# A change to a kernel

A Trainium2 kernel in raw Bass for eight cores. Each change is traced through the code before it is run; then its result is given, and at the end why.

## The inputs

The reference program's inputs, by name, type and shape, before any split over the cores:

~~~text
L0_attn_x: float32 [8, 2048, 1024]
L0_attn_Wq: float32 [1024, 1024]
L0_attn_Wk: float32 [1024, 1024]
L0_attn_Wv: float32 [1024, 1024]
L0_attn_Wo: float32 [1024, 1024]
L0_ffn_W1: float32 [4096, 1024]
L0_ffn_b1: float32 [4096]
L0_ffn_W2: float32 [1024, 4096]
L0_ffn_b2: float32 [1024]
L1_attn_Wq: float32 [1024, 1024]
L1_attn_bq: float32 [1024]
L1_attn_Wk: float32 [1024, 1024]
L1_attn_bk: float32 [1024]
L1_attn_Wv: float32 [1024, 1024]
L1_attn_bv: float32 [1024]
L1_attn_Wo: float32 [1024, 1024]
L1_attn_bo: float32 [1024]
L1_attn_U: float32 [64, 32]
L1_attn_V: float32 [64, 32]
L1_ffn_router_w: float32 [8, 1024]
L1_ffn_w_gate: float32 [8, 1024, 4096]
L1_ffn_w_up: float32 [8, 1024, 4096]
L1_ffn_w_down: float32 [8, 4096, 1024]
~~~

## The kernel

This version passes the check below. Parts that the changes do not touch are left out, as marked.

~~~python
import contextlib
import numpy as np
import concourse.bass as bass
import concourse.mybir as mybir
from concourse.bass_utils import run_bass_kernel_spmd
from concourse.bass_core_rust import IndirectOffsetOnAxis
F32 = mybir.dt.float32
BF16 = mybir.dt.bfloat16
I32 = mybir.dt.int32
AF = mybir.ActivationFunctionType
ALU = mybir.AluOpType
AX = mybir.AxisListType
N_CORES = 8
D, T, H, HD, R, FF, NE = 1024, 2048, 16, 64, 32, 4096, 8
DC, KC, FC = D // 128, T // 128, FF // 128
TH = T // 2
LN_EPS = 1e-5
NZERO = 16
class Prog:
    def __init__(self, nc, stack):
        self.nc, self.stack = nc, stack
        sb = lambda name, shape, dt: stack.enter_context(nc.sbuf_tensor(name, shape, dt))
        self.psum = stack.enter_context(nc.psum_tensor("ps", [128, 4096], F32))
        self.ident = sb("ident", [128, 128], F32)
        self.identb = sb("identb", [128, 128], BF16)
        self.ones_row = sb("ones_row", [1, 512], BF16)
# ... lines 27 to 30 left out
        self.ustrictb = sb("ustrictb", [128, 128], BF16)
        self.eps = sb("eps", [128, 1], F32)
        self.onesb = sb("onesb", [128, 128], BF16)
# ... lines 34 to 40 left out
        self.casts, self.zeros = 0, 0
        self.zeroed, self.dispatched = one("xg_zeroed"), one("xg_dispatched")
        self.ring = [one(f"ring_landed{i}") for i in range(RING)]
# ... lines 44 to 47 left out
    def sbuf(self, name, shape, dt):
        self.nbuf += 1
        return self.nc.sbuf_tensor(f"{name}_{self.nbuf}", shape, dt)
# ... lines 51 to 57 left out
                def _(g):
                    for a, b in zip(cut, cut[1:]):
                        g.sem_clear(range(nums[a], nums[b - 1] + 1))
# ... lines 61 to 64 left out
    def bank(self, b, w=512, p=128, p0=0):
        return self.psum[p0:p0 + p, b * 512:b * 512 + w]
# ... lines 67 to 93 left out
def layernorm(k, x_tm, xln, weights=(), nb=8):
# ... lines 95 to 102 left out
        def _(q):
            for tc in range(KC):
                b = tc % nb
                if tc >= nb:
                    q.wait_ge(nm, tc - nb + 1)
                q.dma_start(out=xi[:, b * D:(b + 1) * D], in_=x_tm[tc * 128:(tc + 1) * 128, :]).then_inc(ld[b], 16)
        @block.gpsimd
        def _(g):
            for dst, src in weights:
                g.dma_start(out=dst.rearrange("p (c n) -> p c n", c=DC),
                            in_=src.rearrange("(c p) n -> p c n", p=128)).then_inc(k.cast_landed, 16)
                k.casts += 1
        @block.vector
        def _(v):
            def stats(tc):
                b = tc % nb
                v.wait_ge(ld[b], 16 * (tc // nb + 1))
                if tc >= nb:
                    v.wait_ge(ag, tc - nb + 1)
                v.bn_stats(stt[:, b * 12:b * 12 + 6], xi[:, b * D:b * D + 512])
                v.bn_stats(stt[:, b * 12 + 6:b * 12 + 12], xi[:, b * D + 512:b * D + 1024]).then_inc(st, 1)
            def aggregate(tc):
                b = tc % nb
                v.wait_ge(st, tc + 1)
                if tc >= nb:
                    v.wait_ge(nm, tc - nb + 1)
                v.bn_aggr(mv[:, 2 * b:2 * b + 2], stt[:, b * 12:b * 12 + 12]).then_inc(ag, 1)
            def inverse(tc):
                b = tc % nb
                v.wait_ge(sq, tc + 1)
                v.reciprocal(rstd[:, b:b + 1], mv[:, 2 * b + 1:2 * b + 2]).then_inc(rs, 1)
            def normalise(tc):
                b = tc % nb
                v.wait_ge(rs, tc + 1)
                if tc >= 2:
                    v.wait_ge(tr, tc - 1)
                v.tensor_scalar(xn[:, (tc % 2) * D:(tc % 2) * D + D], xi[:, b * D:(b + 1) * D], mv[:, 2 * b:2 * b + 1],
                                rstd[:, b:b + 1], ALU.subtract, ALU.mult).then_inc(nm, 1)
# ... lines 141 to 150 left out
        def _(pe):
            for tc in range(KC):
                pe.wait_ge(nm, tc + 1)
                if tc >= 2:
                    pe.wait_ge(ev, tc - 1)
                for dc in range(DC):
                    o = (tc % 2) * D + dc * 128
                    m = pe.transpose(k.bankb(6 + tc % 2, 1024)[:, dc * 128:dc * 128 + 128], xn[:, o:o + 128], k.identb[:, :])
                m.then_inc(tr, 1)
# ... lines 160 to 179 left out
    part = {m: m - m // 3 for m in range(n_all // 2) if m % 3 < 2}
    with k.sbuf("qkv_w", [128, 6 * 1024], F32) as w, k.sbuf("qkv_abs", [128, 1024], BF16) as ab, nc.Block() as block:
        @block.sync
        def _(s):
            for i in range(64):
                if i >= 6:
                    s.wait_ge((sumv, suma)[i % 2], i // 2 - 2)
                s.dma_start(out=w[:, i % 6 * 1024:i % 6 * 1024 + 1024],
                            in_=views[i // 32][:, i % 32 * 1024:i % 32 * 1024 + 1024]).then_inc(ld[i % 6], 16)
# ... lines 189 to 237 left out
def attention(k, q, kk, v, y, P, causal, scale, zero, weights=(), prefetch=None):
    nc = k.nc
    w = 128 // P
    sc, ex, msk, av, cp, rc, zr = k.sems("at_scores", "at_exp", "at_mask", "at_av", "at_copied", "at_recip", "at_zero")
    items = [(g, qi) for g in range(H // P) for qi in range(4)]
    groups, width, diag = [], [], []
    if causal:
        for i, (g, qi) in enumerate(items):
# ... lines 246 to 255 left out
        every = [(i, j, kc, 0) for i in range(len(items)) for kc in range(KC) for j in range(P)]
# ... lines 257 to 260 left out
    ng = len(groups)
    lag = 3 if causal else 2
    nr = lag + 2
    segs = [sorted({e[0] for e, o in gr}) for gr in groups]
    nseg = [sum(len(s) for s in segs[:n]) for n in range(ng + 1)]
    ndiag = [sum(diag[:n]) for n in range(ng + 1)]
    last = {i: n for n in range(ng) for i in segs[n]}
# ... lines 268 to 272 left out
        def _(s):
            s.wait_ge(zr, 1)
            rows = zero.rearrange("(p a) d -> p a d", p=128)
            n = rows.shape[1] // NZERO
            for i in range(NZERO):
                s.dma_start(out=rows[:, i * n:(i + 1) * n, :],
                            in_=zrow[:, :].unsqueeze(1).to_broadcast([128, n, D])).then_inc(k.zeroed, 16)
            k.zeros += NZERO
            s.wait_ge(k.zeroed, 16 * k.zeros)
        @block.gpsimd
        def _(g):
            g.memset(zrow[:, :], 0.0).then_inc(zr, 1)
            for dst, src in weights:
                g.dma_start(out=dst.rearrange("p (c n) -> p c n", c=DC),
                            in_=src.rearrange("(c p) n -> p c n", p=128)).then_inc(k.cast_landed, 16)
                k.casts += 1
            if prefetch is not None:
                prefetch(g)
# ... lines 291 to 327 left out
        def _(s):
            for n in range(ng):
                s.wait_ge(sc, n + 1)
                if n >= nr:
                    s.wait_ge(av, nseg[n - nr + 1])
                s.activation(p[:, (n % nr) * 1536:(n % nr) * 1536 + width[n]],
                             k.psum[:, (n % 2) * 1536:(n % 2) * 1536 + width[n]], AF.Exp, scale=scale).then_inc(ex, 1)
# ... lines 335 to 360 left out
def out_proj_residual(k, w, y, nd, x_in, x_out, bias=None):
    nc = k.nc
    ld0, ld1, ld2, ld3, st0, st1, st2, st3, mm, add = k.sems(
        "op_x0", "op_x1", "op_x2", "op_x3", "op_st0", "op_st1", "op_st2", "op_st3", "op_mm", "op_add")
    ld, st = (ld0, ld1, ld2, ld3), (st0, st1, st2, st3)
# ... lines 366 to 398 left out
        def _(v):
            for tc in range(KC):
                v.wait_ge(mm, tc + 1)
                v.wait_ge(ld[tc % 4], 16 * (tc // 4 + 1))
                xt = xi[:, (tc % 4) * D:(tc % 4) * D + D]
                v.tensor_add(xt, k.psum[:, (tc % 2) * 1024:(tc % 2) * 1024 + 1024], xt).then_inc(add, 1)
def l0_attention(k, x_in, x_out, W, xg, w1, w2):
    with contextlib.ExitStack() as es:
        sb = lambda name, n: es.enter_context(k.sbuf(name, [128, n], BF16))
        xln, q, kk, v = sb("a_xln", DC * T), sb("a_q", DC * T), sb("a_k", DC * T), sb("a_v", KC * D)
# ... lines 409 to 415 left out
def l0_ffn(k, x_in, x_out, W):
    nc = k.nc
    in0, in1, in2, in3, rs0, rs1, st0, st1, sca, scm, sts, agg, sqr, rsd, low, til, tr, ev, lb, mm, ge, ym, ad = k.sems(
        "f_in0", "f_in1", "f_in2", "f_in3", "f_res0", "f_res1", "f_st0", "f_st1", "f_scale", "f_scale_mm", "f_stats", "f_aggr", "f_sqrt", "f_rstd", "f_low", "f_tile", "f_tr", "f_evac",
        "f_b1", "f_mm", "f_gelu", "f_ymm", "f_add")
    ind, rsl, sto = (in0, in1, in2, in3), (rs0, rs1), (st0, st1)
    k.casts += 1
    items = [("x", 0, t) for t in range(4)] + [("w", i, 0) for i in range(64)] + [("x", c, t) for c in (1, 2, 3) for t in range(4)]
    x_item = {it[1:]: i for i, it in enumerate(items) if it[0] == "x"}
    with contextlib.ExitStack() as es:
        sb = lambda name, shape, dt: es.enter_context(k.sbuf(name, shape, dt))
        w1t, w2t = sb("f_w1t", [128, DC * FF], BF16), sb("f_w2t", [128, FC * D], BF16)
        h, xln = sb("f_h", [128, FC * 512], BF16), sb("f_xln", [128, 2 * DC * 512], BF16)
# ... lines 429 to 431 left out
        stt, mv, rstd = sb("f_stt", [128, 4 * 12], F32), sb("f_mv", [128, 8], F32), sb("f_rstd", [128, 4], F32)
        tot, row = sb("f_tot", [128, 2], F32), sb("f_row", [1, 4], F32)
        block = es.enter_context(nc.Block())
        w1v, w2v = w1t.rearrange("p (c n) -> p c n", c=DC), w2t.rearrange("p (c n) -> p c n", c=FC)
        xv = xln.rearrange("p (b c t) -> p b c t", b=2, c=DC)
        var = mv.rearrange("p (t s) -> p t s", s=2)[:, :, 1]
# ... lines 438 to 445 left out
        def place(i):
            kind, a, t = items[i]
            if kind == "x":
                return xv[:, a % 2, :, t * 128:t * 128 + 128]
            if a < 32:
                return w1v[:, :, a * 128:(a + 1) * 128]
            r, c = divmod(a - 32, 4)
            return w2v[:, c * 8:c * 8 + 8, r * 128:(r + 1) * 128]
# ... lines 454 to 491 left out
        def _(g):
            g.dma_start(out=b2[0:1, :], in_=W["b2"].rearrange("(a d) -> a d", a=1)).then_inc(k.cast_landed, 16)
# ... lines 494 to 543 left out
            def normalise(c, t):
                i = x_item[c, t]
                if i >= 2:
                    v.wait_ge(tr, i - 1)
                v.tensor_scalar(made(i), staged(i), mv[:, 2 * t:2 * t + 1], rstd[:, t:t + 1], ALU.subtract, ALU.mult).then_inc(til, 1)
# ... lines 549 to 635 left out
        def _(s):
            def roots(c):
# ... lines 638 to 656 left out
def fold_low_rank(k, W, wqz, wkz, wvz, woz, bqk, bvz, bo, spare):
    nc = k.nc
    lw, lo, lv, lb = k.fold_landed
    mm, ev, tr, tcp, bm, be = k.sems("fo_mm", "fo_read", "fo_tr", "fo_tr_read", "fo_b_mm", "fo_b_read")
    with contextlib.ExitStack() as es:
        sb = lambda name, n, p=128: es.enter_context(k.sbuf(name, [p, n], BF16))
# ... lines 663 to 665 left out
        block = es.enter_context(nc.Block())
# ... lines 667 to 680 left out
        def _(pe):
# ... lines 682 to 703 left out
            for n in range(16):
                hg, half = divmod(n, 4)[0], n % 2
# ... lines 706 to 722 left out
        def _(s):
            for i in range(DC):
                s.wait_ge(tr, i + 1)
                s.activation(wot[:, i * D:(i + 1) * D], k.bankb(6 + i % 2, 1024), AF.Copy).then_inc(tcp, 1)
        @block.vector
        def _(vec):
# ... lines 729 to 734 left out
            for n in range(16):
                hg, half = divmod(n, 4)[0], n % 2
# ... lines 737 to 746 left out
def low_rank_projections(k, xln, wqz, wkz, wvz, bqk, bvz, zq, zk, zv):
    nc = k.nc
    mm, eva, evv = k.sems("lp_mm", "lp_read_act", "lp_read_dve")
    n_fm = 32
    with nc.Block() as block:
# ... lines 752 to 771 left out
        def target(n):
            if n >= n_fm:
                return zv[:, (n - n_fm) * 512:(n - n_fm) * 512 + 512]
            which, r = divmod(n, 16)
            return (zq, zk)[which][:, r * 512:r * 512 + 512]
        @block.scalar
        def _(s):
            for n in range(1, n_fm + KC, 2):
                s.wait_ge(mm, n + 1)
                if n < n_fm:
                    which, oc = n // 16, (n % 16) // 4
                    s.activation(target(n), k.bank(n % 4), AF.Identity, bias=bqk[:, which * 4 + oc:which * 4 + oc + 1]).then_inc(eva, 1)
                else:
                    s.activation(target(n), k.bank(n % 4), AF.Copy).then_inc(eva, 1)
        @block.vector
        def _(vec):
            for n in range(0, n_fm + KC, 2):
                vec.wait_ge(mm, n + 1)
                if n < n_fm:
                    which, oc = n // 16, (n % 16) // 4
# ... lines 792 to 1009 stand in the diff
    k.nbuf += 1
    label = lambda part, v="": f"tiles{k.nbuf}_{part}{v}"
    def choose(lo, hi):
        if lo == hi:
            eng.br(label("first", lo))
# ... lines 1015 to 1018 left out
        choose(mid + 1, hi)
        nc.enter_bb(label("upto", f"{lo}_{mid}"))
        choose(lo, mid)
    choose(0, CT)
# ... lines 1023 to 1035 left out
def load_slot(k, g, W, ring, s):
# ... lines 1037 to 1043 left out
    g.dma_start(out=weight_slot(ring, s).rearrange("p (c n) -> p c n", c=8), in_=src).then_inc(k.ring[s % RING], 16)
# ... lines 1045 to 1049 left out
def experts(k, W, xg, ye, ntile, ring):
    nc = k.nc
    names = ("x_landed0", "x_landed1", "x_tr", "x_evac", "gu", "silu", "h", "down0", "down1", "y0", "y1", "y0_st", "y1_st")
    hs = k.sems(*[f"ex_{n}_{e}" for n in names for e in range(NE)], "ex_slots_read", "ex_x_done", "ex_y_done", "ex_y_stored")
    xl0, xl1, xtr, xev, gum, sil, hdn, dm0, dm1, yv0, yv1, ys0, ys1 = [hs[i * NE:(i + 1) * NE] for i in range(len(names))]
    rel, xall, yall, yfin = hs[len(names) * NE:]
    xl, dm, yv, ys, wl = (xl0, xl1), (dm0, dm1), (yv0, yv1), (ys0, ys1), k.ring
    with contextlib.ExitStack() as es:
        sb = lambda name, shape, dt: es.enter_context(k.sbuf(name, shape, dt))
# ... lines 1059 to 1064 left out
        block = es.enter_context(nc.Block())
        def group_tiles(g):
            return range(4 * g, min(4 * g + 4, CT))
        tiles = {}
        def counts(name, eng):
            tiles[name] = [eng.value_load(ntile[0:1, e:e + 1]) for e in range(NE + 1)]
            return tiles[name]
# ... lines 1072 to 1079 stand in the diff
            nt = counts("sync", q)
            def load(e, g):
                n = len(group_tiles(g))
                r = e * T + g * 512
                q.dma_start(out=xs[:, 0:n * D].rearrange("p (a n) -> p a n", a=n),
                            in_=xg[r:r + n * 128, :].rearrange("(a p) n -> p a n", p=128)).then_inc(xl[g % 2][e], 16)
# ... lines 1086 to 1092 left out
            for e in range(NE):
# ... lines 1094 to 1099 left out
                for dh in range(2):
                    def store(t):
# ... lines 1102 to 1104 left out
                        q.dma_start(out=ye[r:r + 128, dh * 512:dh * 512 + 512], in_=y[:, o:o + 512]).then_inc(ys[dh][e], 16)
# ... lines 1106 to 1113 left out
        def _(pe):
# ... lines 1115 to 1167 left out
            def down(e, dh):
                s0 = SLOTS * e + GU_SLOTS + 4 * dh
# ... lines 1170 to 1199 left out
        def _(s):
# ... lines 1201 to 1206 left out
            def gates(e):
                def part(vn, fcs):
# ... lines 1209 to 1261 left out
    rel, xl, xtr, xev, gum, sil, hdn, dm, yv, ys = [hs[i * NE:(i + 1) * NE] for i in range(len(names))]
# ... lines 1263 to 1265 left out
        sb = lambda name, shape, dt: es.enter_context(k.sbuf(name, shape, dt))
# ... lines 1267 to 1272 left out
        block = es.enter_context(nc.Block())
# ... lines 1274 to 1383 left out
def combine(k, x_in, out_tm, ye, pidx, cwt):
    nc = k.nc
    names = ("x", "sum", "st")
    hs = k.sems(*[f"co_{n}{b}" for n in names for b in range(4)])
    ldx, ad, st = hs[0:4], hs[4:8], hs[8:12]
    with k.sbuf("co_x", [128, 4 * D], F32) as xi, k.sbuf("co_y", [128, 4 * 2 * D], BF16) as yb, nc.Block() as block:
        @block.sync
        def _(q):
            def load(tc):
                b = tc % 4
                if tc >= 4:
                    q.wait_ge(st[b], 16 * (tc // 4))
                q.dma_start(out=xi[:, b * D:b * D + D], in_=x_in[tc * 128:(tc + 1) * 128, :]).then_inc(ldx[b], 16)
            for tc in range(3):
                load(tc)
            for tc in range(KC):
                b = tc % 4
                q.wait_ge(ad[b], 2 * (tc // 4 + 1))
                q.dma_start(out=out_tm[tc * 128:(tc + 1) * 128, :], in_=xi[:, b * D:b * D + D]).then_inc(st[b], 16)
# ... lines 1403 to 1407 left out
        def _(g):
            rows = g.to_reg(NE * T - 1)
            for tc in range(KC):
# ... lines 1411 to 1413 left out
                for c in range(2):
                    g.indirect_dma_start(yb[:, (2 * b + c) * D:(2 * b + c + 1) * D], None, ye[:, :],
                                         IndirectOffsetOnAxis(pidx[:, c * KC + tc:c * KC + tc + 1], 0),
                                         bounds_check=rows, oob_is_err=False).then_inc(k.gathered[b], 16)
        @block.vector
        def _(v):
            for tc in range(KC):
                b = tc % 4
                xt = xi[:, b * D:b * D + D]
                v.wait_ge(ldx[b], 16 * (tc // 4 + 1))
                v.wait_ge(k.gathered[b], 32 * (tc // 4 + 1))
                v.scalar_tensor_tensor(xt, yb[:, 2 * b * D:2 * b * D + D], cwt[:, tc:tc + 1], xt, ALU.mult, ALU.add).then_inc(ad[b], 1)
                v.wait_ge(ad[b], 2 * (tc // 4) + 1)
                v.scalar_tensor_tensor(xt, yb[:, (2 * b + 1) * D:(2 * b + 2) * D], cwt[:, KC + tc:KC + tc + 1], xt,
                                       ALU.mult, ALU.add).then_inc(ad[b], 1)
def layer1(k, x_in, x_mid, out_tm, Wa, Wf, xg, ye):
    with k.sbuf("m_pidx", [128, 2 * KC], I32) as pidx, k.sbuf("m_cw", [128, 2 * KC], F32) as cwt, \
# ... lines 1431 to 1440 stand in the diff
WSHAPES = {
    "L0_attn_Wq": (D, D), "L0_attn_Wk": (D, D), "L0_attn_Wv": (D, D), "L0_attn_Wo": (D, D),
    "L0_ffn_W1": (FF, D), "L0_ffn_b1": (FF,), "L0_ffn_W2": (D, FF), "L0_ffn_b2": (D,),
    "L1_attn_Wq": (D, D), "L1_attn_bq": (D,), "L1_attn_Wk": (D, D), "L1_attn_bk": (D,),
    "L1_attn_Wv": (D, D), "L1_attn_bv": (D,), "L1_attn_Wo": (D, D), "L1_attn_bo": (D,),
    "L1_attn_U": (HD, R), "L1_attn_V": (HD, R),
# ... lines 1447 to 1449 left out
def build_program():
    nc = bass.Bass("TRN2", target_bir_lowering=False)
    stack = contextlib.ExitStack()
    k = Prog(nc, stack)
    wd = {n: nc.dram_tensor(n, list(s), F32, kind="ExternalInput").ap() for n, s in WSHAPES.items()}
    part = lambda prefix: {n[len(prefix):]: a for n, a in wd.items() if n.startswith(prefix)}
    x0 = nc.dram_tensor("x0", [T, D], F32, kind="ExternalInput").ap()
    out = nc.dram_tensor("out", [T, D], F32, kind="ExternalOutput").ap()
    tokens = lambda name: nc.dram_tensor(name, [T, D], F32, kind="Internal").ap()
    x1, x2, x3 = tokens("x1"), tokens("x2"), tokens("x3")
    xg = nc.dram_tensor("xg", [NE * T, D], BF16, kind="Internal").ap()
    ye = nc.dram_tensor("ye", [NE * T, D], BF16, kind="Internal").ap()
# ... lines 1462 to 1474 left out
~~~

## The check

Each version is built for the chip and then run in the instruction-level simulator with its race detector on. The run must end, and the outputs must be finite and agree with the reference within bounds. A version can fail by a data race, a semaphore race, a deadlock, NaN or inf, wrong values, a read of memory that it has not written, or a refusal by the build. The simulator fills memory that was never written with NaN and refuses most reads of bytes that still belong to an earlier tile.

## Change 1, to the kernel above

~~~diff
--- before.py
+++ after.py
@@ -792,218 +792,351 @@
                     vec.tensor_scalar(target(n), k.bank(n % 4), bqk[:, which * 4 + oc:which * 4 + oc + 1], None, ALU.add).then_inc(evv, 1)
                 else:
                     vec.tensor_copy(target(n), k.bank(n % 4)).then_inc(evv, 1)
-def l1_attention(k, x_in, x_out, W, ye, ring, prefetch):
-    with contextlib.ExitStack() as es:
-        sb = lambda name, n, p=128, dt=BF16: es.enter_context(k.sbuf(name, [p, n], dt))
-        y, zq, zk, zv = sb("b_y", 4 * T), sb("b_zq", 4 * T), sb("b_zk", 4 * T), sb("b_zv", KC * 512)
-        woz, bo = sb("b_woz", 4 * D), sb("b_bo", D, 1)
-        bqk, bvz = sb("b_bqk", 8, 128, F32), sb("b_bvz", 512, 1)
-        wqz, wkz, wvz = [ring[:, i * DC * 512:(i + 1) * DC * 512] for i in range(3)]
-        xln = ring[:, 3 * DC * 512:3 * DC * 512 + DC * T]
-        fold_low_rank(k, W, wqz, wkz, wvz, woz, bqk, bvz, bo, ring[:, 3 * DC * 512:])
-        layernorm(k, x_in, xln, nb=6)
-        low_rank_projections(k, xln, wqz, wkz, wvz, bqk, bvz, zq, zk, zv)
-        attention(k, zq, zk, zv, y, 4, False, float(R) ** -0.5, ye, prefetch=prefetch)
-        out_proj_residual(k, woz, y, 4, x_in, x_out, bias=bo)
-def route(k, x_in, W, xg, pidx, cwt, ntile):
+def attention_and_routing(k, zq, zk, zv, woz, bo, x_in, x_mid, router_w, ring, prefetch, ye, xg, pidx, cwt, ntile):
     nc = k.nc
-    ld0, ld1, ld2, ld3, lw, st, ag, sq, rs, nm, xb, tr, ev, lg, ch, exd, cst, mkd, rkd, pid = k.sems(
-        "ro_x0", "ro_x1", "ro_x2", "ro_x3", "ro_w", "ro_stats", "ro_aggr", "ro_sqrt", "ro_rstd", "ro_norm", "ro_bf16", "ro_tr",
-        "ro_evac", "ro_logits", "ro_chain", "ro_exp", "ro_const", "ro_mask", "ro_rank", "ro_index")
-    ld = (ld0, ld1, ld2, ld3)
+    ld0, ld1, ld2, ld3, st0, st1, st2, st3, lw, sc, ex, av, cp, rc, zr, pst, rel, sts, agg, sqr, rsd, xbs, nrm, ch, exd, mkd, \
+        pid, cst = k.sems(
+            "ar_x0", "ar_x1", "ar_x2", "ar_x3", "ar_st0", "ar_st1", "ar_st2", "ar_st3", "ar_router", "ar_scores", "ar_exp",
+            "ar_av", "ar_copied", "ar_y", "ar_zero", "ar_step", "ar_step_read", "ar_stats", "ar_aggr", "ar_sqrt", "ar_rstd",
+            "ar_xbf16", "ar_norm", "ar_chain", "ar_softmax_exp", "ar_mask", "ar_index", "ar_const")
+    ld, st = (ld0, ld1, ld2, ld3), (st0, st1, st2, st3)
+    P, w, lag, nr, scale = 4, 32, 2, 4, float(R) ** -0.5
+    items = [(g, qi) for qi in range(4) for g in range(4)]
+    every = [(i, j, kc) for i in range(16) for kc in range(KC) for j in range(P)]
+    groups, width = [], []
+    for a in range(0, len(every), 5):
+        five = every[a:a + 5]
+        groups.append([(five[0], 0, 512, 0), (five[1], 0, 512, 512), (five[2], 0, 256, 1024)])
+        groups.append([(five[2], 256, 256, 0)] + [(e, 0, 512, 256 + 512 * b) for b, e in enumerate(five[3:])])
+        width += [1280, 256 + 512 * len(five[3:])]
+    ng = len(groups)
+    segs = [sorted({x[0][0] for x in gr}) for gr in groups]
+    nseg = [sum(len(x) for x in segs[:n]) for n in range(ng + 1)]
+    last = {i: n for n in range(ng) for i in segs[n]}
+    end = ng + lag
+    steps = [("project", t, hf) for t in range(4) for hf in range(2)] + [
+        ("turn", 0, 0), ("turn", 0, 1), ("turn", 1, 0), ("logits", 0, 0), ("turn", 1, 1), ("turn", 2, 0), ("logits", 1, 0),
+        ("turn", 2, 1), ("turn", 3, 0), ("logits", 2, 0), ("turn", 3, 1), ("logits", 3, 0), ("ranks", 0, 0)]
+    S, K = len(steps), 23
+    at = {x: u for u, x in enumerate(steps)}
+    when = {}
+    def plan(n, *what):
+        when.setdefault(n, []).append(what)
+    for c in range(4):
+        done = [last[min(4 * c + 3 + a, 15)] + lag for a in range(3)]
+        n = lambda a, d: done[a] + d if c < 3 else end
+        for u in range(8):
+            plan(n(0, 4 + 2 * u), "step", c, u)
+        plan(n(0, 22), "roots", c)
+        plan(n(1, 1), "normalise", c)
+        for u in range(8, S - 1):
+            plan(n(1, 3 + 15 * (u - 8) // 8), "step", c, u)
+        plan(n(2, 2), "logits_max", c)
+        plan(n(2, 5), "logits_exp", c)
+        plan(n(2, 6), "choose", c)
+        plan(n(2, 14), "step", c, S - 1)
+    def place(c, u):
+        return 7 if c < 3 else (7, 0, 1, 2)[u % 4]
     with contextlib.ExitStack() as es:
         sb = lambda name, shape, dt: es.enter_context(k.sbuf(name, shape, dt))
-        xi, xn = sb("ro_xi", [128, 4 * D], F32), sb("ro_xn", [128, 2 * D], F32)
-        xnb = sb("ro_xnb", [128, KC * D], BF16)
-        xt = sb("ro_xt", [128, 2 * D], F32)
-        stt, mv, rstd = sb("ro_st", [128, 4 * 12], F32), sb("ro_mv", [128, 8], F32), sb("ro_rs", [128, 4], F32)
-        rwt = sb("ro_rwt", [128, DC * NE], F32)
-        ci, cf = sb("ro_ci", [128, 2 * NE], I32), sb("ro_cf", [128, 2 * NE], F32)
-        big = lambda name: sb(name, [128, KC * NE], F32).rearrange("p (t e) -> p t e", e=NE)
-        col = lambda name: sb(name, [128, KC], F32)
-        s0, s1, s2, sel1, sel2 = big("ro_s0"), big("ro_s1"), big("ro_s2"), big("ro_sel1"), big("ro_sel2")
-        c0, m1, m2, i0, rd, pf = col("ro_c0"), col("ro_m1"), col("ro_m2"), col("ro_i0"), col("ro_rd"), col("ro_pf")
-        mk = sb("ro_mk", [128, KC * NE], BF16)
-        cnt = sb("ro_cnt", [128, NE], I32)
+        p, y = sb("ar_p", [128, nr * 1280], BF16), sb("ar_y", [128, 2 * 4 * 512], BF16)
+        raw, inv, zrow = sb("ar_raw", [128, 1024], F32), sb("ar_inv", [128, 512], F32), sb("ar_zrow", [128, D], BF16)
+        stt, mv, rstd = sb("ar_stt", [128, 4 * 12], F32), sb("ar_mv", [128, 8], F32), sb("ar_rstd", [128, 4], F32)
+        rwt = sb("ar_rwt", [128, DC * NE], F32)
+        ci, cf, base = sb("ar_ci", [128, 2 * NE], I32), sb("ar_cf", [128, 2 * NE], F32), sb("ar_base", [128, NE], F32)
+        big = lambda name, dt=F32: sb(name, [128, 4 * NE], dt).rearrange("p (t e) -> p t e", e=NE)
+        col = lambda name: sb(name, [128, 4], F32)
+        lgt, s0, s1, s2, sel1, sel2 = big("ar_lg"), big("ar_s0"), big("ar_s1"), big("ar_s2"), big("ar_sel1"), big("ar_sel2")
+        mk = sb("ar_mk", [128, 4 * NE], BF16)
+        c0, m1, m2, i0, rd, pf = col("ar_c0"), col("ar_m1"), col("ar_m2"), col("ar_i0"), col("ar_rd"), col("ar_pf")
+        cnt = sb("ar_cnt", [128, NE], I32)
         block = es.enter_context(nc.Block())
-        wide = lambda c: c[:, :].unsqueeze(2).to_broadcast([128, KC, NE])
-        each = lambda c: c.unsqueeze(1).to_broadcast([128, KC, NE])
-        logits = k.bank(4, KC * NE).rearrange("p (t e) -> p t e", e=NE)
-        rank = k.bank(5, KC * NE).rearrange("p (t e) -> p t e", e=NE)
+        spare = ring.bitcast(F32)[:, 8 * SLOT // 2:12 * SLOT // 2]
+        x = [spare[:, t * D:(t + 1) * D] for t in range(4)]
+        xt = [spare[:, 4 * D + b * D:4 * D + (b + 1) * D] for b in range(2)]
+        xnb = [ring[:, 11 * SLOT + t * D:11 * SLOT + (t + 1) * D] for t in range(4)]
+        var = mv.rearrange("p (t s) -> p t s", s=2)[:, :, 1]
+        wide = lambda a: a[:, :].unsqueeze(2).to_broadcast([128, 4, NE])
+        each = lambda a: a.unsqueeze(1).to_broadcast([128, 4, NE])
+        row = lambda c, t: slice((4 * c + t) * 128, (4 * c + t) * 128 + 128)
         @block.sync
         def _(q):
             with nc.allow_non_contiguous_dma("router weights by feature"):
                 for dc in range(DC):
                     q.dma_start(out=rwt[:, dc * NE:dc * NE + NE],
-                                in_=W["router_w"][:, dc * 128:dc * 128 + 128].rearrange("e p -> p e")).then_inc(lw, 16)
-            for tc in range(KC):
-                b = tc % 4
-                if tc >= 4:
-                    q.wait_ge(nm, tc - 3)
-                q.dma_start(out=xi[:, b * D:(b + 1) * D], in_=x_in[tc * 128:(tc + 1) * 128, :]).then_inc(ld[b], 16)
+                                in_=router_w[:, dc * 128:dc * 128 + 128].rearrange("e p -> p e")).then_inc(lw, 16)
+            for t in range(4):
+                q.dma_start(out=x[t], in_=x_in[row(0, t), :]).then_inc(ld[t], 16)
+            q.wait_ge(zr, 1)
+            rows = ye.rearrange("(p a) d -> p a d", p=128)
+            n = rows.shape[1] // NZERO
+            for i in range(NZERO):
+                q.dma_start(out=rows[:, i * n:(i + 1) * n, :],
+                            in_=zrow[:, :].unsqueeze(1).to_broadcast([128, n, D])).then_inc(k.zeroed, 16)
+            k.zeros += NZERO
+            for c in range(4):
+                for t in range(4):
+                    q.wait_ge(rel, S * c + 2 * t + 2)
+                    q.dma_start(out=x_mid[row(c, t), :], in_=x[t]).then_inc(st[t], 16)
+                if c < 3:
+                    for t in range(4):
+                        q.wait_ge(pst, S * c + at["turn", t, 1] + 1)
+                        q.dma_start(out=x[t], in_=x_in[row(c + 1, t), :]).then_inc(ld[t], 16)
+            for t in range(4):
+                q.wait_ge(st[t], 16 * 4)
+            q.wait_ge(k.zeroed, 16 * k.zeros)
         @block.gpsimd
         def _(g):
+            g.memset(zrow[:, :], 0.0).then_inc(zr, 1)
             g.iota(ci[:, 0:NE], pattern=[[-1, NE]], base=NE, channel_multiplier=0)
             g.iota(ci[:, NE:2 * NE], pattern=[[T, NE]], base=0, channel_multiplier=0).then_inc(cst, 1)
-            rows = g.to_reg(NE * T - 1)
-            g.wait_ge(pid, 2)
-            g.wait_ge(xb, KC)
-            for tc in range(KC):
-                for c in range(2):
-                    g.indirect_dma_start(xg[:, :], IndirectOffsetOnAxis(pidx[:, c * KC + tc:c * KC + tc + 1], 0),
-                                         xnb[:, tc * D:(tc + 1) * D], None,
-                                         bounds_check=rows, oob_is_err=False).then_inc(k.dispatched, 16)
+            prefetch(g)
+            limit = g.to_reg(NE * T - 1)
+            for c in range(4):
+                g.wait_ge(xbs, 4 * (c + 1))
+                g.wait_ge(pid, 2 * (c + 1))
+                for tc in range(4 * c, 4 * c + 4):
+                    for b in range(2):
+                        g.indirect_dma_start(xg[:, :], IndirectOffsetOnAxis(pidx[:, b * KC + tc:b * KC + tc + 1], 0),
+                                             xnb[tc % 4], None, bounds_check=limit, oob_is_err=False).then_inc(k.dispatched, 16)
             g.wait_ge(k.dispatched, 16 * 2 * KC)
+        @block.tensor
+        def _(pe):
+            def scores(n):
+                if n >= 2:
+                    pe.wait_ge(ex, n - 1)
+                for (i, j, kc), q0, wd, o in groups[n]:
+                    g, qi = items[i]
+                    m = pe.matmul(k.psum[:, (n % 2) * 1280 + o:(n % 2) * 1280 + o + wd],
+                                  zk[j * w:j * w + w, g * T + kc * 128:g * T + kc * 128 + 128],
+                                  zq[j * w:j * w + w, g * T + qi * 512 + q0:g * T + qi * 512 + q0 + wd])
+                m.then_inc(sc, 1)
+            def values(n):
+                pe.wait_ge(ex, n + 1)
+                for i in segs[n]:
+                    part = [a for a in groups[n] if a[0][0] == i]
+                    g, qi = items[i]
+                    if i >= 1 and part[0][0][1:] == (0, 0) and part[0][1] == 0:
+                        pe.wait_ge(cp, 2 * i)
+                    for bank, ones in ((5, False), (6, True)):
+                        for (i_, j, kc), q0, wd, o in part:
+                            lhs = k.onesb[:, 0:w] if ones else zv[:, kc * 512 + (g * P + j) * w:kc * 512 + (g * P + j) * w + w]
+                            m = pe.matmul(k.bank(bank)[j * w:j * w + w, q0:q0 + wd], lhs,
+                                          p[:, (n % nr) * 1280 + o:(n % nr) * 1280 + o + wd],
+                                          start=kc == 0, stop=kc == KC - 1)
+                    m.then_inc(av, 1)
+            def step(c, u):
+                kind, t, hf = steps[u]
+                a = S * c + u
+                bank = place(c, u)
+                if c < 3:
+                    if a >= 1:
+                        pe.wait_ge(rel, a)
+                else:
+                    pe.wait_ge(rel, a - 3 if u >= 3 else S * c)
+                    if u == 0:
+                        pe.wait_ge(ex, ng)
+                if kind == "project":
+                    if u == 0:
+                        pe.wait_ge(rc, 2 * (4 * c + 4))
+                    for g in range(4):
+                        o = (c % 2) * 2048 + g * 512 + t * 128
+                        pe.matmul(k.bank(bank), y[:, o:o + 128], woz[:, g * D + hf * 512:g * D + hf * 512 + 512],
+                                  start=g == 0, stop=False)
+                    m = pe.matmul(k.bank(bank), k.ones_row[0:1, 0:128], bo[0:1, hf * 512:hf * 512 + 512], start=False, stop=True)
+                elif kind == "turn":
+                    pe.wait_ge(nrm, 4 * c + t + 1)
+                    for j in range(4):
+                        m = pe.transpose(k.bank(bank)[:, j * 128:j * 128 + 128],
+                                         x[t][:, hf * 512 + j * 128:hf * 512 + j * 128 + 128], k.ident[:, :])
+                elif kind == "logits":
+                    pe.wait_ge(rel, S * c + at["turn", t, 1] + 1)
+                    if t == 0 and c == 0:
+                        pe.wait_ge(lw, 16 * DC)
+                    for dc in range(DC):
+                        m = pe.matmul(k.bank(bank, NE), xt[t % 2][:, dc * 128:dc * 128 + 128], rwt[:, dc * NE:dc * NE + NE],
+                                      start=dc == 0, stop=dc == DC - 1)
+                else:
+                    pe.wait_ge(mkd, c + 1)
+                    pe.matmul(k.bank(bank, 4 * NE), k.ustrictb[:, :], mk[:, :], start=True, stop=False)
+                    for b in range(3):
+                        pe.matmul(k.bank(bank, 4 * NE)[:, (b + 1) * NE:4 * NE].rearrange("p (t e) -> p t e", e=NE), k.onesb[:, :],
+                                  mk[:, b * NE:b * NE + NE].unsqueeze(1).to_broadcast([128, 3 - b, NE]), start=False, stop=b == 2)
+                    for b in range(4):
+                        m = pe.matmul(k.bank(bank, 5 * NE)[:, 4 * NE:5 * NE], k.onesb[:, :], mk[:, b * NE:b * NE + NE],
+                                      start=b == 0, stop=b == 3)
+                m.then_inc(pst, 1)
+            for n in range(end + 1):
+                if n < ng:
+                    scores(n)
+                if lag <= n < end:
+                    values(n - lag)
+                for kind, *arg in when.get(n, ()):
+                    if kind == "step":
+                        step(*arg)
+        @block.scalar
+        def _(s):
+            for n in range(end + 1):
+                for kind, *arg in when.get(n, ()):
+                    if kind == "roots":
+                        s.wait_ge(agg, 4 * (arg[0] + 1))
+                        s.activation(var, var, AF.Sqrt, bias=k.eps[:, :]).then_inc(sqr, 1)
+                    elif kind == "logits_exp":
+                        s.wait_ge(ch, K * arg[0] + 2)
+                        s.activation(s1, s0, AF.Exp).then_inc(exd, 1)
+                if n < ng:
+                    s.wait_ge(sc, n + 1)
+                    if n >= nr:
+                        s.wait_ge(av, nseg[n - nr + 1])
+                    s.activation(p[:, (n % nr) * 1280:(n % nr) * 1280 + width[n]],
+                                 k.psum[:, (n % 2) * 1280:(n % 2) * 1280 + width[n]], AF.Exp, scale=scale).then_inc(ex, 1)
         @block.vector
         def _(v):
-            def stats(tc):
-                b = tc % 4
-                v.wait_ge(ld[b], 16 * (tc // 4 + 1))
-                if tc >= 4:
-                    v.wait_ge(ag, tc - 3)
-                v.bn_stats(stt[:, b * 12:b * 12 + 6], xi[:, b * D:b * D + 512])
-                v.bn_stats(stt[:, b * 12 + 6:b * 12 + 12], xi[:, b * D + 512:b * D + 1024]).then_inc(st, 1)
-            def aggregate(tc):
-                b = tc % 4
-                v.wait_ge(st, tc + 1)
-                if tc >= 4:
-                    v.wait_ge(nm, tc - 3)
-                v.bn_aggr(mv[:, 2 * b:2 * b + 2], stt[:, b * 12:b * 12 + 12]).then_inc(ag, 1)
-            def inverse(tc):
-                b = tc % 4
-                v.wait_ge(sq, tc + 1)
-                v.reciprocal(rstd[:, b:b + 1], mv[:, 2 * b + 1:2 * b + 2]).then_inc(rs, 1)
-            def normalise(tc):
-                b = tc % 4
-                v.wait_ge(rs, tc + 1)
-                if tc >= 2:
-                    v.wait_ge(tr, tc - 1)
-                    v.wait_ge(xb, tc - 1)
-                v.tensor_scalar(xn[:, (tc % 2) * D:(tc % 2) * D + D], xi[:, b * D:(b + 1) * D], mv[:, 2 * b:2 * b + 1],
-                                rstd[:, b:b + 1], ALU.subtract, ALU.mult).then_inc(nm, 1)
-            for i in range(KC + 3):
-                if i < KC:
-                    stats(i)
-                if 1 <= i <= KC:
-                    aggregate(i - 1)
-                if 2 <= i <= KC + 1:
-                    inverse(i - 2)
-                if i >= 3:
-                    normalise(i - 3)
+            def finish(i, done):
+                g, qi = items[i]
+                v.wait_ge(av, done)
+                if i >= 1:
+                    v.wait_ge(rc, 2 * i)
+                v.tensor_copy(raw[:, 0:512], k.bank(5)).then_inc(cp, 1)
+                v.tensor_copy(raw[:, 512:1024], k.bank(6)).then_inc(cp, 1)
+                v.wait_ge(cp, 2 * i + 2)
+                v.reciprocal(inv[:, :], raw[:, 512:1024]).then_inc(rc, 1)
+                v.wait_ge(rc, 2 * i + 1)
+                o = (qi % 2) * 2048 + g * 512
+                v.tensor_mul(y[:, o:o + 512], raw[:, 0:512], inv[:, :]).then_inc(rc, 1)
+            def take(c, u):
+                kind, t, hf = steps[u]
+                a = S * c + u
+                bank = place(c, u)
+                v.wait_ge(pst, a + 1)
+                if kind == "project":
+                    half = x[t][:, hf * 512:hf * 512 + 512]
+                    v.wait_ge(ld[t], 16 * (c + 1))
+                    v.tensor_add(half, k.bank(bank), half).then_inc(rel, 1)
+                    v.wait_ge(rel, a + 1)
+                    stats = v.bn_stats(stt[:, t * 12 + hf * 6:t * 12 + hf * 6 + 6], half)
+                    if hf:
+                        stats.then_inc(sts, 1)
+                        v.wait_ge(sts, 4 * c + t + 1)
+                        v.bn_aggr(mv[:, 2 * t:2 * t + 2], stt[:, t * 12:t * 12 + 12]).then_inc(agg, 1)
+                elif kind == "turn":
+                    v.tensor_copy(xt[t % 2][:, hf * 512:hf * 512 + 512], k.bank(bank)).then_inc(rel, 1)
+                elif kind == "logits":
+                    v.tensor_copy(lgt[:, t, :], k.bank(bank, NE)).then_inc(rel, 1)
+                else:
+                    rows_of(c, k.bank(bank, 4 * NE).rearrange("p (t e) -> p t e", e=NE), k.bank(bank, 5 * NE)[:, 4 * NE:5 * NE])
+            def normalise(c):
+                v.wait_ge(sqr, c + 1)
+                v.reciprocal(rstd[:, :], var).then_inc(rsd, 1)
+                v.wait_ge(rsd, c + 1)
+                if c >= 1:
+                    v.wait_ge(k.dispatched, 16 * 8 * c)
+                for t in range(4):
+                    v.wait_ge(st[t], 16 * (c + 1))
+                    v.tensor_scalar(xnb[t], x[t], mv[:, 2 * t:2 * t + 1], rstd[:, t:t + 1], ALU.subtract, ALU.mult).then_inc(xbs, 1)
+                    v.tensor_scalar(x[t], x[t], mv[:, 2 * t:2 * t + 1], rstd[:, t:t + 1], ALU.subtract, ALU.mult).then_inc(nrm, 1)
+            def logits_max(c):
+                v.wait_ge(rel, S * c + S - 1)
+                v.reduce_max(c0[:, :], lgt, axis=AX.X).then_inc(ch, 1)
+                v.wait_ge(ch, K * c + 1)
+                v.tensor_sub(s0, lgt, wide(c0)).then_inc(ch, 1)
+            def choose(c):
+                b = K * c
+                v.wait_ge(exd, c + 1)
+                v.reduce_sum(c0[:, :], s1, axis=AX.X).then_inc(ch, 1)
+                v.wait_ge(ch, b + 3)
+                v.reciprocal(rd[:, :], c0[:, :]).then_inc(ch, 1)
+                v.wait_ge(ch, b + 4)
+                v.tensor_mul(s0, s1, wide(rd)).then_inc(ch, 1)
+                v.wait_ge(ch, b + 5)
+                v.reduce_max(m1[:, :], s0, axis=AX.X).then_inc(ch, 1)
+                v.wait_ge(ch, b + 6)
+                v.tensor_tensor(s1, s0, wide(m1), ALU.is_equal).then_inc(ch, 1)
+                v.wait_ge(ch, b + 7)
+                v.tensor_mul(s1, s1, each(cf[:, 0:NE])).then_inc(ch, 1)
+                v.wait_ge(ch, b + 8)
+                v.reduce_max(i0[:, :], s1, axis=AX.X).then_inc(ch, 1)
+                v.wait_ge(ch, b + 9)
+                v.tensor_tensor(sel1, s1, wide(i0), ALU.is_equal).then_inc(ch, 1)
+                v.wait_ge(ch, b + 10)
+                v.scalar_tensor_tensor(s2, sel1, -4.0, s0, ALU.mult, ALU.add).then_inc(ch, 1)
+                v.wait_ge(ch, b + 11)
+                v.reduce_max(m2[:, :], s2, axis=AX.X).then_inc(ch, 1)
+                v.wait_ge(ch, b + 12)
+                v.tensor_tensor(s1, s2, wide(m2), ALU.is_equal).then_inc(ch, 1)
+                v.wait_ge(ch, b + 13)
+                v.tensor_mul(s1, s1, each(cf[:, 0:NE])).then_inc(ch, 1)
+                v.wait_ge(ch, b + 14)
+                v.reduce_max(i0[:, :], s1, axis=AX.X).then_inc(ch, 1)
+                v.wait_ge(ch, b + 15)
+                v.tensor_tensor(sel2, s1, wide(i0), ALU.is_equal).then_inc(ch, 1)
+                v.wait_ge(ch, b + 16)
+                v.tensor_add(mk.rearrange("p (t e) -> p t e", e=NE), sel1, sel2).then_inc(mkd, 1)
+                v.tensor_add(rd[:, :], m1[:, :], m2[:, :]).then_inc(ch, 1)
+                v.wait_ge(ch, b + 17)
+                v.reciprocal(c0[:, :], rd[:, :]).then_inc(ch, 1)
+                v.wait_ge(ch, b + 18)
+                v.tensor_mul(cwt[:, 4 * c:4 * c + 4], m1[:, :], c0[:, :])
+                v.tensor_mul(cwt[:, KC + 4 * c:KC + 4 * c + 4], m2[:, :], c0[:, :])
+            def rows_of(c, rank, count):
+                b = K * c
+                v.tensor_add(s0, rank, each(base[:, :])).then_inc(ch, 1)
+                v.wait_ge(ch, b + 19)
+                v.tensor_add(base[:, :], count, base[:, :]).then_inc(rel, 1)
+                v.tensor_mul(s1, s0, sel1).then_inc(ch, 1)
+                v.tensor_mul(s2, s0, sel2).then_inc(ch, 1)
+                v.wait_ge(ch, b + 20)
+                v.reduce_sum(pf[:, :], s1, axis=AX.X).then_inc(ch, 1)
+                v.wait_ge(ch, b + 21)
+                v.reduce_sum(i0[:, :], s2, axis=AX.X).then_inc(ch, 1)
+                v.wait_ge(ch, b + 22)
+                v.tensor_copy(pidx[:, 4 * c:4 * c + 4], pf[:, :]).then_inc(pid, 1)
+                v.wait_ge(ch, b + 23)
+                v.tensor_copy(pidx[:, KC + 4 * c:KC + 4 * c + 4], i0[:, :]).then_inc(pid, 1)
             v.wait_ge(cst, 1)
-            v.tensor_copy(cf[:, :], ci[:, :]).then_inc(ch, 1)
-            v.wait_ge(lg, KC)
-            v.reduce_max(c0[:, :], logits, axis=AX.X).then_inc(ch, 1)
-            v.wait_ge(ch, 2)
-            v.tensor_sub(s0, logits, wide(c0)).then_inc(ch, 1)
-            v.wait_ge(exd, 1)
-            v.reduce_sum(c0[:, :], s1, axis=AX.X).then_inc(ch, 1)
-            v.wait_ge(ch, 4)
-            v.reciprocal(rd[:, :], c0[:, :]).then_inc(ch, 1)
-            v.wait_ge(ch, 5)
-            v.tensor_mul(s0, s1, wide(rd)).then_inc(ch, 1)
-            v.wait_ge(ch, 6)
-            v.reduce_max(m1[:, :], s0, axis=AX.X).then_inc(ch, 1)
-            v.wait_ge(ch, 7)
-            v.tensor_tensor(s1, s0, wide(m1), ALU.is_equal).then_inc(ch, 1)
-            v.wait_ge(ch, 8)
-            v.tensor_mul(s1, s1, each(cf[:, 0:NE])).then_inc(ch, 1)
-            v.wait_ge(ch, 9)
-            v.reduce_max(i0[:, :], s1, axis=AX.X).then_inc(ch, 1)
-            v.wait_ge(ch, 10)
-            v.tensor_tensor(sel1, s1, wide(i0), ALU.is_equal).then_inc(ch, 1)
-            v.wait_ge(ch, 11)
-            v.scalar_tensor_tensor(s2, sel1, -4.0, s0, ALU.mult, ALU.add).then_inc(ch, 1)
-            v.wait_ge(ch, 12)
-            v.reduce_max(m2[:, :], s2, axis=AX.X).then_inc(ch, 1)
-            v.wait_ge(ch, 13)
-            v.tensor_tensor(s1, s2, wide(m2), ALU.is_equal).then_inc(ch, 1)
-            v.wait_ge(ch, 14)
-            v.tensor_mul(s1, s1, each(cf[:, 0:NE])).then_inc(ch, 1)
-            v.wait_ge(ch, 15)
-            v.reduce_max(i0[:, :], s1, axis=AX.X).then_inc(ch, 1)
-            v.wait_ge(ch, 16)
-            v.tensor_tensor(sel2, s1, wide(i0), ALU.is_equal).then_inc(ch, 1)
-            v.wait_ge(ch, 17)
-            v.tensor_add(mk.rearrange("p (t e) -> p t e", e=NE), sel1, sel2).then_inc(mkd, 1)
-            v.tensor_add(rd[:, :], m1[:, :], m2[:, :]).then_inc(ch, 1)
-            v.wait_ge(ch, 18)
-            v.reciprocal(c0[:, :], rd[:, :]).then_inc(ch, 1)
-            v.wait_ge(ch, 19)
-            v.tensor_mul(cwt[:, 0:KC], m1[:, :], c0[:, :])
-            v.tensor_mul(cwt[:, KC:2 * KC], m2[:, :], c0[:, :])
-            v.wait_ge(rkd, 1)
-            v.tensor_add(s0, rank, each(cf[:, NE:2 * NE])).then_inc(ch, 1)
-            v.tensor_scalar_add(cnt[:, :], k.bank(6, NE), 127.0).then_inc(ch, 1)
-            v.wait_ge(ch, 21)
-            v.tensor_single_scalar(ntile[:, 0:NE], cnt[:, :], 7, ALU.arith_shift_right).then_inc(ch, 1)
-            v.tensor_mul(s1, s0, sel1).then_inc(ch, 1)
-            v.tensor_mul(s2, s0, sel2).then_inc(ch, 1)
-            v.wait_ge(ch, 23)
-            v.reduce_sum(pf[:, :], s1, axis=AX.X).then_inc(ch, 1)
-            v.wait_ge(ch, 24)
-            v.reduce_sum(i0[:, :], s2, axis=AX.X).then_inc(ch, 1)
+            v.tensor_copy(cf[:, :], ci[:, :])
+            v.tensor_copy(base[:, :], ci[:, NE:2 * NE]).then_inc(cst, 1)
+            v.wait_ge(cst, 2)
+            for n in range(end + 1):
+                if lag <= n < end:
+                    for a, i in enumerate(segs[n - lag]):
+                        if last[i] == n - lag:
+                            finish(i, nseg[n - lag] + a + 1)
+                for kind, *arg in when.get(n, ()):
+                    if kind == "step":
+                        take(*arg)
+                    elif kind == "normalise":
+                        normalise(*arg)
+                    elif kind == "logits_max":
+                        logits_max(*arg)
+                    elif kind == "choose":
+                        choose(*arg)
+            v.wait_ge(rel, S * 4)
+            v.tensor_sub(base[:, :], base[:, :], cf[:, NE:2 * NE]).then_inc(cst, 1)
+            v.wait_ge(cst, 3)
+            v.tensor_scalar_add(cnt[:, :], base[:, :], 127.0).then_inc(cst, 1)
+            v.wait_ge(cst, 4)
+            v.tensor_single_scalar(ntile[:, 0:NE], cnt[:, :], 7, ALU.arith_shift_right).then_inc(cst, 1)
+            v.wait_ge(cst, 5)
             v.reduce_max(ntile[:, NE:NE + 1], ntile[:, 0:NE], axis=AX.X)
-            v.wait_ge(ch, 25)
-            v.tensor_copy(pidx[:, 0:KC], pf[:, :]).then_inc(pid, 1)
-            v.wait_ge(ch, 26)
-            v.tensor_copy(pidx[:, KC:2 * KC], i0[:, :]).then_inc(pid, 1)
-        @block.tensor
-        def _(pe):
-            pe.wait_ge(lw, 16 * DC)
-            for tc in range(KC + 1):
-                if tc < KC:
-                    b = tc % 2
-                    pe.wait_ge(nm, tc + 1)
-                    if tc >= 2:
-                        pe.wait_ge(ev, tc - 1)
-                    for dc in range(DC):
-                        m = pe.transpose(k.psum[:, b * 1024 + dc * 128:b * 1024 + dc * 128 + 128],
-                                         xn[:, b * D + dc * 128:b * D + dc * 128 + 128], k.ident[:, :])
-                    m.then_inc(tr, 1)
-                if tc >= 1:
-                    t0 = tc - 1
-                    b = t0 % 2
-                    pe.wait_ge(ev, t0 + 1)
-                    for dc in range(DC):
-                        m = pe.matmul(k.bank(4, KC * NE)[:, t0 * NE:t0 * NE + NE],
-                                      xt[:, b * D + dc * 128:b * D + dc * 128 + 128],
-                                      rwt[:, dc * NE:dc * NE + NE], start=dc == 0, stop=dc == DC - 1)
-                    m.then_inc(lg, 1)
-            pe.wait_ge(mkd, 1)
-            pe.matmul(k.bank(5, KC * NE), k.ustrictb[:, :], mk[:, :], start=True, stop=False)
-            for tc in range(KC - 1):
-                pe.matmul(k.bank(5, KC * NE)[:, (tc + 1) * NE:KC * NE].rearrange("p (t e) -> p t e", e=NE), k.onesb[:, :],
-                          mk[:, tc * NE:tc * NE + NE].unsqueeze(1).to_broadcast([128, KC - 1 - tc, NE]),
-                          start=False, stop=tc == KC - 2)
-            for tc in range(KC):
-                m = pe.matmul(k.bank(6, NE), k.onesb[:, :], mk[:, tc * NE:tc * NE + NE], start=tc == 0, stop=tc == KC - 1)
-            m.then_inc(rkd, 1)
-        @block.scalar
-        def _(s):
-            def copies(tc):
-                b = tc % 2
-                s.wait_ge(nm, tc + 1)
-                s.activation(xnb[:, tc * D:(tc + 1) * D], xn[:, b * D:b * D + D], AF.Copy).then_inc(xb, 1)
-                s.wait_ge(tr, tc + 1)
-                if tc >= 2:
-                    s.wait_ge(lg, tc - 1)
-                s.activation(xt[:, b * D:b * D + D], k.psum[:, b * 1024:b * 1024 + 1024], AF.Copy).then_inc(ev, 1)
-            for tc in range(KC + 2):
-                if tc < KC:
-                    b = tc % 4
-                    s.wait_ge(ag, tc + 1)
-                    s.activation(mv[:, 2 * b + 1:2 * b + 2], mv[:, 2 * b + 1:2 * b + 2], AF.Sqrt, bias=k.eps[:, :]).then_inc(sq, 1)
-                if tc >= 2:
-                    copies(tc - 2)
-            s.wait_ge(ch, 3)
-            s.activation(s1, s0, AF.Exp).then_inc(exd, 1)
+def l1_attention(k, x_in, x_mid, Wa, Wf, ye, ring, prefetch, xg, pidx, cwt, ntile):
+    with contextlib.ExitStack() as es:
+        sb = lambda name, n, p=128, dt=BF16: es.enter_context(k.sbuf(name, [p, n], dt))
+        zq, zk, zv = sb("b_zq", 4 * T), sb("b_zk", 4 * T), sb("b_zv", KC * 512)
+        woz, bo = sb("b_woz", 4 * D), sb("b_bo", D, 1)
+        bqk, bvz = sb("b_bqk", 8, 128, F32), sb("b_bvz", 512, 1)
+        wqz, wkz, wvz = [ring[:, i * DC * 512:(i + 1) * DC * 512] for i in range(3)]
+        xln = ring[:, 3 * DC * 512:3 * DC * 512 + DC * T]
+        fold_low_rank(k, Wa, wqz, wkz, wvz, woz, bqk, bvz, bo, ring[:, 3 * DC * 512:])
+        layernorm(k, x_in, xln, nb=6)
+        low_rank_projections(k, xln, wqz, wkz, wvz, bqk, bvz, zq, zk, zv)
+        attention_and_routing(k, zq, zk, zv, woz, bo, x_in, x_mid, Wf["router_w"], ring, prefetch, ye, xg, pidx, cwt, ntile)
 CT = 9
 CAP = CT * 128
 GU_BLOCKS = {0: (), 1: ((0, 128),), 2: ((0, 256),), 3: ((0, 384),), 4: ((0, 512),),
              5: ((0, 384), (384, 256)), 6: ((0, 384), (384, 384)), 7: ((0, 512), (512, 384)), 8: ((0, 512), (512, 512)),
              9: ((0, 384), (384, 384), (768, 384))}
-RING, SLOT = 12, 4096
+RING, SLOT, AHEAD = 12, 4096, 8
 GU_SLOTS, SLOTS = 16, 24
 def by_tiles(k, eng, nt, first, rest):
     nc = k.nc
@@ -1072,8 +1205,9 @@
         @block.gpsimd
         def _(g):
             counts("gpsimd", g)
-            for s in range(RING, SLOTS * NE):
-                g.wait_ge(rel, s - RING + 1)
+            for s in range(AHEAD, SLOTS * NE):
+                if s >= RING:
+                    g.wait_ge(rel, s - RING + 1)
                 load_slot(k, g, W, ring, s)
         @block.sync
         def _(q):
@@ -1431,10 +1565,9 @@
             k.sbuf("m_nt", [128, NE + 1], I32) as ntile:
         with k.sbuf("m_ring", [128, RING * SLOT], BF16) as ring:
             def prefetch(g):
-                for s in range(RING):
+                for s in range(AHEAD):
                     load_slot(k, g, Wf, ring, s)
-            l1_attention(k, x_in, x_mid, Wa, ye, ring, prefetch)
-            route(k, x_mid, Wf, xg, pidx, cwt, ntile)
+            l1_attention(k, x_in, x_mid, Wa, Wf, ye, ring, prefetch, xg, pidx, cwt, ntile)
             tiles = experts(k, Wf, xg, ye, ntile, ring)
         overflow(k, Wf, xg, ye, ntile, tiles)
         combine(k, x_mid, out_tm, ye, pidx, cwt)
~~~

### Trace

1. Inventory.
 - The hunk at 792 removes `l1_attention` and `route`. It adds `attention_and_routing`: 28 semaphores, score buffers `k.psum[:, (n % 2) * 1280 ...]`, accumulators in banks 5 and 6, steps in bank 7 (and 0, 1, 2 for chunk 3). Tiles are `p`, `y`, `raw`, `inv`, `x`, `xt`, `xnb`, `base`; the last three slots of routing data lie in `ring` slots 8 to 11.
 - Same hunk: `AHEAD = 8`.
 - Hunk at 1072: the experts' loader starts at slot 8 and waits on `rel` only from slot 12.
 - Hunk at 1431: the prefetch covers 8 slots, and one call replaces two.

2. Ring overlap. `xln` ends at 12288 + 16384 = 28672 and belongs to an earlier block. `spare` starts at fp32 column 16384, bf16 column 32768, slot 8. Four `x` and two `xt` take 6144 fp32, ending at bf16 column 45056 = 11 * 4096, where `xnb` starts; its 4096 columns fill slot 11. The prefetch writes slots 0 to 7 only. Slots 8 to 11 are loaded in the next block, after `g.wait_ge(k.dispatched, 16 * 2 * KC)`. The ring move closes.

3. Step counting. `steps` has 8 + 12 + 1 = 21 entries, so S = 21. Each `take` gives one `rel`, ranks through the `base` add. For c < 3, PE waits `rel >= a` before reusing bank 7. In chunk 3, u = 4 returns to bank 7 and waits `rel >= a - 3`, which covers u = 0. Banks 0 to 2 are entered after `pe.wait_ge(ex, ng)`. This closes.

4. `ch` counting with K = 23. `logits_max` gives 2, `choose` reaches 18, and `rows_of` gives 19, 20, 21, 22, 23. The waits b+20, b+21, b+22 and b+23 match s1, s2, `pf` and `i0`. `mk` is rewritten after the vector queue has waited for the previous ranks step through `pst`. No mismatch.

5. DMA on `x`. The store waits `rel, S*c + 2t + 2`, so both halves are added. `normalise` waits `st[t] >= 16*(c+1)` before the in-place write. The reload waits for turn (t,1) through `pst`, and the next add waits `ld[t] >= 16*(c+1)`. `xnb` is rewritten after `k.dispatched >= 128*c`; chunk c's scatters are issued only after `xbs` of that same chunk, so no later increments can fill the wait. Both close.

6. Can the queues block one another? 1024 elements in fives give 205 fives and ng = 410. An item spans about 25.6 groups. Chunk 0's projections end at done+18, roots come at +22, normalise about +26. PE at iteration n needs ACT only through n-1, and vector's `finish` precedes its `take` in the iteration. A group with items i-1 and i signals `av` for i-1 before it waits `cp, 2 * i`. At `end`, list order is steps, roots, normalise, steps, max, exp, choose, ranks on every engine. No cycle.

7. `y` is double-buffered by `qi % 2`. Item 8 overwrites chunk 0's half long after `take(0, 7)` waited for the projection matmuls. `raw` is guarded by `rc, 2 * i`. These close.

8. Score banks. Even n uses columns 0 to 1279: pieces at 0 (bank 0), 512 (bank 1), 1024 to 1279 (low half of bank 2). Odd n uses 1280 to 2559: piece at 1280 to 1535 (high half of bank 2), 1536 (bank 3), 2048 (bank 4). No piece crosses a bank, but the two buffers share bank 2. The removed call used 1536 columns a buffer, three whole banks each.

9. Is PE's write into one half of bank 2 ordered with ACT's read of the other? PE has `if n >= 2: pe.wait_ge(ex, n - 1)`.
 - n = 1: no `ex` wait. ACT starts `exp(0)` at `sc >= 1`, reading columns 0 to 1279 on all partitions, bank 2 included. PE goes straight from `scores(0)` to `scores(1)`, whose first matmul writes columns 1280 to 1535, bank 2.
 - n = 2: the wait is `ex >= 1`, so exp(0) is done. `exp(1)` may be reading 1280 to 2303 while PE writes 1024 to 1279.
 - n = 200: the wait is `ex >= 199`; `exp(199)` is the 200th increment and stays unordered with `scores(200)`. The preceding `values(197)` waits only `ex >= 198`.
 - n = 409, the last: width is 256 + 512 = 768 because the final five holds four elements. Its first piece is again bank 2, with `ex >= 408`, so `exp(408)` is unordered.
 The bytes are disjoint, yet the Trainium skill's PSUM page states that a TensorE write and a ScalarE read in one bank and quadrant at once raise `PSUM_COLLISION`, disjoint columns included, and asks for guards by bank. No line orders the pair.

10. Accumulation flags of the split element. `every` index 2 is (0, 2, 0): kc = 0, j = 2, `five[2]`. In group 0 it writes bank 5 partitions 64 to 95, columns 0 to 255, with `start=kc == 0` true; in group 1, columns 256 to 511, again with start true. By the Trainium skill's PSUM page, a first matmul clears the written bits of the whole bank in that quadrant. Columns 0 to 255 lose their bits, and (0, 2, 1), index 6, full width with start false, overwrites them there. Key chunk 0 drops out of both numerator (bank 5) and denominator (bank 6) for those queries. The ratio stays finite and covers 15 of 16 key chunks. The same recurs in other items when 64i + j is 2 modulo 5. By that page it is a value fault on a chip.

11. Remaining places. SBUF: ring 96 KiB, zq/zk/zv 48, woz 8, bo and bvz 3, p 10, y 8, raw, inv and zrow 8, a few small ones; about 182 KiB plus constants, well under the usable size. `ranks` reads one PSUM input per vector instruction. GpSimd touches no PSUM. `base` and `cf` are written before use behind `cst, 2`.

12. Weighing. The bank 2 overlap starts at group 1 and has no ordering line on any schedule; a detector of bank conflicts meets it while the kernel runs. The lost partial sum of step 10 is certain too under the written-bit rule, but comes later, from `values(1)` on. The forecast is a race by PSUM bank conflict, with wrong values as the second candidate.

Verdict before the run: it fails with a data race (chance of passing: 17 in 100).

### Result

The version failed with a data race.

~~~text
PsumBankConflict: PSUM bank conflict (core 0): Activation READ(ps) and the earlier PE WRITE(ps) both use PSUM bank 2, partitions 0-31, and nothing orders them: the earlier instruction is PE instruction #6830 and engine Activation is only synchronized with PE instructions through #6829.
Prior Instruction I-12393 :  PE Matmult out=[dt.float32@ps_set+1280:[[4096, 128], [1, 256]]] in=[dt.bfloat16@b_zq_45_set+524544:[[8192, 32], [1, 256]], dt.bfloat16@b_zk_46_set+524288:[[8192, 32], [1, 128]]] start_tensor_calc=True stop_tensor_calc=True tile_size=(32, 128) tile_position=(64, 0) 
Current Instruction I-17502 : ACT Activation out=[dt.bfloat16@ar_p_65_set:[[5120, 128], [1, 1280]]] in=[dt.float32@ps_set:[[4096, 128], [1, 1280]], 0, 0.1767766952966369, 0] func=ActivationFunctionType.Exp  update:S[ar_exp_64]++1
~~~

## Trying a fix

Step 9 found it at n = 1: the Matmult writing `ps` from 1280 in row tile (64, 0), PE #6830, against `exp(0)` reading columns 0 to 1279, synchronized only through #6829. Whole-bank buffers, three banks then two, separate them; unsplit elements also end step 10's double start.

~~~diff
--- before.py
+++ after.py
@@ -807,7 +807,8 @@
     for a in range(0, len(every), 5):
         five = every[a:a + 5]
-        groups.append([(five[0], 0, 512, 0), (five[1], 0, 512, 512), (five[2], 0, 256, 1024)])
-        groups.append([(five[2], 256, 256, 0)] + [(e, 0, 512, 256 + 512 * b) for b, e in enumerate(five[3:])])
-        width += [1280, 256 + 512 * len(five[3:])]
+        groups.append([(e, 0, 512, 512 * b) for b, e in enumerate(five[:3])])
+        groups.append([(e, 0, 512, 512 * b) for b, e in enumerate(five[3:])])
+        width += [1536, 512 * len(five[3:])]
+    slot = lambda n: (n % nr) // 2 * 2560 + (n % 2) * 1536
     ng = len(groups)
     segs = [sorted({x[0][0] for x in gr}) for gr in groups]
@@ -908,5 +909,5 @@
                 for (i, j, kc), q0, wd, o in groups[n]:
                     g, qi = items[i]
-                    m = pe.matmul(k.psum[:, (n % 2) * 1280 + o:(n % 2) * 1280 + o + wd],
+                    m = pe.matmul(k.psum[:, (n % 2) * 1536 + o:(n % 2) * 1536 + o + wd],
                                   zk[j * w:j * w + w, g * T + kc * 128:g * T + kc * 128 + 128],
                                   zq[j * w:j * w + w, g * T + qi * 512 + q0:g * T + qi * 512 + q0 + wd])
@@ -923,5 +924,5 @@
                             lhs = k.onesb[:, 0:w] if ones else zv[:, kc * 512 + (g * P + j) * w:kc * 512 + (g * P + j) * w + w]
                             m = pe.matmul(k.bank(bank)[j * w:j * w + w, q0:q0 + wd], lhs,
-                                          p[:, (n % nr) * 1280 + o:(n % nr) * 1280 + o + wd],
+                                          p[:, slot(n) + o:slot(n) + o + wd],
                                           start=kc == 0, stop=kc == KC - 1)
                     m.then_inc(av, 1)
@@ -989,6 +990,6 @@
                     if n >= nr:
                         s.wait_ge(av, nseg[n - nr + 1])
-                    s.activation(p[:, (n % nr) * 1280:(n % nr) * 1280 + width[n]],
-                                 k.psum[:, (n % 2) * 1280:(n % 2) * 1280 + width[n]], AF.Exp, scale=scale).then_inc(ex, 1)
+                    s.activation(p[:, slot(n):slot(n) + width[n]],
+                                 k.psum[:, (n % 2) * 1536:(n % 2) * 1536 + width[n]], AF.Exp, scale=scale).then_inc(ex, 1)
         @block.vector
         def _(v):
~~~

Even groups use banks 0 to 2 and odd groups banks 3 and 4, so each reuse falls under `ex >= n - 1`. Offsets 0, 1536, 2560 and 4096 fit `p` in its 5120 columns. `ng` stays 410, and each quadrant starts once per item. Item ends move by at most a group, within the plan's margins. The remaining risk is a later fault in routing or the experts that this stop hid. Chance of passing: 85 in 100.

The patched version passed the check.

The run confirms that the repack passes in the simulator; it was not run on a chip. It cures the conflict: the two score buffers no longer share a bank, and the existing `ex` waits order each reuse. It adds no wait and keeps the five-bank budget and the size of `p`. That the patch also ended step 10's double `start` follows from the code, since no run tested that part alone. The printed code shows no other place to mend.

## Why change 1 failed

The rule is a bank rule: a TensorE write and a ScalarE read of one PSUM bank and quadrant need an order even where their bytes are disjoint. The Trainium skill's PSUM page gives `PSUM_COLLISION` and mostly wrong data for the reader. A chip would be harmed if the two overlapped in time (not run). Before the change, 1536 columns a buffer kept each in its own three banks.

The trace in hindsight. The forecast was right. Step 9 decided it, and its n = 1 case is the pair in the message. Steps 9 and 1 have false words. Step 9: "`exp(1)` may be reading 1280 to 2303"; `width[1]` is 256 + 1024 = 1280, so it reads 1280 to 2559. Step 1: "the last three slots of routing data lie in `ring` slots 8 to 11"; that is four slots, 8 to 10 for `x` and `xt` and 11 for `xnb`. Neither touches the finding.

Step 10's second fault follows from the printed `start=kc == 0` on both halves and the bank-wide clearing of written bits that the step names. The first run stopped before it could show. The pass of the patched version agrees with the closures of steps 3 to 7, whose waits it leaves as they were.

To carry over. When double-buffered PSUM regions are resized or repacked, divide each buffer's first and last column by 512. If two buffers meet inside one bank and share a 32-partition quadrant of it, check that something orders every pair of accesses to that bank by two different engines, such as the matmul into one buffer and the ScalarE read of the other; where an accumulating matmul is split by columns, also check that a second `start` does not clear its sibling's bits.
